# A change to a kernel

A Trainium2 kernel in raw Bass. Each change is traced through the code before it is run; then its result is given, and at the end why.

## The kernel

This version passes the check below. Parts that the changes do not touch are left out, as marked.

~~~python
from contextlib import ExitStack
import concourse.bass as bass
from concourse import mybir
ALU = mybir.AluOpType
ACT = mybir.ActivationFunctionType
F32 = mybir.dt.float32
BF16 = mybir.dt.bfloat16
F16 = mybir.dt.float16
U8 = mybir.dt.uint8
AX_X = mybir.AxisListType.X
P = 128
HD = 8
NJ = 4
NHH = 2
NR = 4
Q = 32
BIG = -float(2 ** 100)
MROW = 24
MSCALE = 256.0
ROUND = 12582912.0
LN_EPS, RMS_EPS, QEPS = 1e-5, 1e-6, 1e-5
QP = 127.0
OFF = 3
NBUF = 3
def xattn_ffn(nc, x, ctx_in, causal, padding, wq, bq, wk, bk, wv, bv, wo, bo, wg, wu, wd, lnw, out):
    B, S, H = x.shape
    I = wg.shape[0]
    KB = H // P
    IB = I // P
    HALF = 512
    NC = I // HALF
    NG = NHH * NJ
    PL = NHH * NR
    SC = float(HD) ** -0.5
    assert S == P and NG * NR * HD == H and PL == 8
    with ExitStack() as ctx:
        def sb(name, shape, dt):
            return ctx.enter_context(nc.sbuf_tensor(name, shape, dt))
        def sem(name):
            return ctx.enter_context(nc.semaphore(name))
        ps_max = ctx.enter_context(nc.psum_tensor("ps_max", [P, 2, HALF], F32))
        ps_exp = ctx.enter_context(nc.psum_tensor("ps_exp", [P, 2, HALF], F32))
        ps_pv = ctx.enter_context(nc.psum_tensor("ps_pv", [P, 2, HALF], F32))
        ps_a = ctx.enter_context(nc.psum_tensor("ps_a", [P, HALF], F32))
        ps_b = ctx.enter_context(nc.psum_tensor("ps_b", [P, HALF], F32))
        X = sb("X", [P, B, H], F32)
        C = sb("C", [P, B, H], F32)
        wq_raw = sb("wq_raw", [P, KB, H], F32)
        wo_raw = sb("wo_raw", [P, KB, H], F32)
        wkv_raw = sb("wkv_raw", [P, H], F32)
        wg_raw = sb("wg_raw", [P, IB * H], F32)
        wu_raw = sb("wu_raw", [P, IB * H], F32)
        wd_raw = sb("wd_raw", [P, KB * I], F32)
        bq_bc = sb("bq_bc", [P, H], F32)
        bkv_bc = sb("bkv_bc", [P, P], F32)
        bo_bc = sb("bo_bc", [P, H], F32)
        lnw_bc = sb("lnw_bc", [P, I], F32)
        causal_u8 = sb("causal_u8", [P, P], U8)
        pad_u8 = sb("pad_u8", [B, P], U8)
        padrow_u8 = sb("padrow_u8", [P, B, P], U8)
# ... lines 61 to 64 left out
        neg_half = sb("neg_half", [P, 8], F32)
# ... lines 66 to 74 left out
        mv1 = sb("mv1", [P, B, 2], F32)
        rs1 = sb("rs1", [P, B], F32)
        var1 = sb("var1", [P, B], F32)
        xn = sb("xn", [P, 2, H], F32)
# ... lines 79 to 84 left out
        QA = sb("QA", [P, NBUF, PL, P], F16)
        KZ = sb("KZ", [P, NBUF, NHH, NJ, P], F16)
        V = sb("V", [P, B, NG, Q], F32)
        mx = sb("mx", [P, 2, NJ, PL], F32)
        mh = sb("mh", [P, 2, NJ * PL], F16)
        mT = sb("mT", [NJ * PL, 2, P], F16)
        PT = sb("PT", [P, 8, HALF], F32)
        OT = sb("OT", [P, NHH, HALF], F32)
# ... lines 93 to 95 left out
        X1 = sb("X1", [P, B, H], F32)
        bn2 = sb("bn2", [P, B, 6], F32)
        mv2 = sb("mv2", [P, B, 2], F32)
        var2 = sb("var2", [P, B], F32)
        rs2 = sb("rs2", [P, B], F32)
        xn2 = sb("xn2", [P, 2, H], F32)
        amx = sb("amx", [P, B], F32)
        sx = sb("sx", [P, B], F32)
        rsx = sb("rsx", [P, B], F32)
        xy = sb("xy", [P, 2, H], F32)
        xq = sb("xq", [P, B, H], BF16)
        wsum = sb("wsum", [P, 3], F32)
        wmean = sb("wmean", [P, 3], F32)
        wscale = sb("wscale", [P, 3], F32)
        junk = sb("junk", [P, IB * H], BF16)
        wg_q = sb("wg_q", [P, IB, H], BF16)
        wu_q = sb("wu_q", [P, IB, H], BF16)
        wd_q = sb("wd_q", [P, KB, I], BF16)
        wgT = sb("wgT", [P, KB, I], BF16)
        wuT = sb("wuT", [P, KB, I], BF16)
        wdT = sb("wdT", [P, IB, H], BF16)
        sg_gate = sb("sg_gate", [P, B], F32)
        su_up = sb("su_up", [P, B], F32)
        xqT = sb("xqT", [P, 2, KB, P], BF16)
        sil = sb("sil", [P, 2, HALF], F32)
        hh_, hw, hy = (raw[:, :].rearrange("p (n i) -> p n i", n=2) for raw in (wg_raw, wu_raw, wd_raw))
        hq = sb("hq", [P, 2, I], BF16)
        hqT = sb("hqT", [P, 2, IB, P], BF16)
        ssq = sb("ssq", [P, B], F32)
        hmx = sb("hmx", [P, B], F32)
        sm = sb("sm", [P, B, 8], F32)
        Y = sb("Y", [P, B, H], F32)
        in_x0, in_x, in_c0, in_c = sem("in_x0"), sem("in_x"), sem("in_c0"), sem("in_c")
        in_wq, in_wkv, in_wo, in_bias, in_mask, in_bo = (sem(n) for n in ("in_wq", "in_wkv", "in_wo", "in_bias", "in_mask", "in_bo"))
        in_ffn = [sem(f"in_ffn{n}") for n in range(3)]
        in_lnw = sem("in_lnw")
# ... lines 132 to 139 left out
        w_ev = sem("w_ev")
        mask_ready = sem("mask_ready")
        stats1 = sem("stats1")
        xn_ready = sem("xn_ready")
        xb_ready = sem("xb_ready")
        a_full, a_free = sem("a_full"), sem("a_free")
        b_full, b_free = sem("b_full"), sem("b_free")
# ... lines 147 to 149 left out
        m_land = [sem("m_land0"), sem("m_land1")]
        exp_full, exp_done = sem("exp_full"), sem("exp_done")
        pv_full, pv_read = sem("pv_full"), sem("pv_read")
        stats2 = sem("stats2")
        xn2_ready = sem("xn2_ready")
        sx_ready = sem("sx_ready")
        xq_ready = sem("xq_ready")
        abs_done = sem("abs_done")
        wsc_ready = sem("wsc_ready")
        w_quant = sem("w_quant")
# ... lines 160 to 162 left out
        g_full, sil_done, u_read = sem("g_full"), sem("sil_done"), sem("u_read")
        h_done = sem("h_done")
        ssq_done = sem("ssq_done")
        sh_ready = sem("sh_ready")
        pw_in, pw_out = sem("pw_in"), sem("pw_out")
        hy_done = sem("hy_done")
        hq_done = sem("hq_done")
        ht_full, ht_free = sem("ht_full"), sem("ht_free")
        o_full, o_free = sem("o_full"), sem("o_free")
        out_done = sem("out_done")
        SLOTS = range(-1, B + 3)
        b_use = {}
        for t in SLOTS:
            for kind, b in (("m", t - 1), ("n0", t - 2), ("o", t - 3), ("n1", t - 2), ("at", t - 2)):
                if 0 <= b < B:
                    b_use[kind, b] = len(b_use)
        def a_use(kind, f):
            return 4 * f + ("xc", "proj", "kt", "qt").index(kind)
        WSLOT = 2
        a_h = ps_a[:, :].bitcast(F16)
        b_h = ps_b[:, :].bitcast(F16)
        block = ctx.enter_context(nc.Block())
        @block.sync
        def _(sp):
            sp.dma_start(X[:, 0, :], x[0, :, :]).then_inc(in_x0, 16)
            sp.dma_start(C[:, 0, :], ctx_in[0, :, :]).then_inc(in_c0, 16)
            sp.dma_start(X[:, 1:B, :], x[1:B, :, :].rearrange("b p h -> p b h")).then_inc(in_x, 16)
            sp.dma_start(C[:, 1:B, :], ctx_in[1:B, :, :].rearrange("b p h -> p b h")).then_inc(in_c, 16)
            sp.dma_start(wo_raw[:, :, :], wo.rearrange("(o p) h -> p o h", p=P)).then_inc(in_wo, 16)
            sp.dma_start(bo_bc[:, :], bo.partition_broadcast(P)).then_inc(in_bo, 16)
            sp.dma_start(wg_raw[:, :].rearrange("p (o h) -> p o h", h=H), wg.rearrange("(o p) h -> p o h", p=P)).then_inc(in_ffn[0], 16)
            sp.dma_start(wu_raw[:, :].rearrange("p (o h) -> p o h", h=H), wu.rearrange("(o p) h -> p o h", p=P)).then_inc(in_ffn[1], 16)
            sp.dma_start(wd_raw[:, :].rearrange("p (o h) -> p o h", h=I), wd.rearrange("(o p) h -> p o h", p=P)).then_inc(in_ffn[2], 16)
            sp.dma_start(lnw_bc[:, :], lnw.partition_broadcast(P)).then_inc(in_lnw, 16)
            for b in range(B):
                sp.wait_ge(b_free, b_use["m", b] + 1)
                for j in range(NJ):
                    sp.dma_start(QA[Q * j + MROW:Q * j + MROW + 1, b % NBUF, :, :],
                                 mT[PL * j:PL * j + PL, b % 2, :]).then_inc(m_land[b % 2], 16)
            for n in range(B):
                sp.wait_ge(o_free, n + 1)
                sp.dma_start(out[n, :, :], Y[:, n, :]).then_inc(out_done, 16)
            sp.wait_ge(out_done, 16 * B)
        @block.gpsimd
        def _(pool):
            g = nc.gpsimd
            steps = [0]
            def after(ins):
                steps[0] += 1
                ins.then_inc(pool_step, 1)
                pool.wait_ge(pool_step, steps[0])
            g.memset(id_f[:, :], 0.0).then_inc(pool_step, 1)
            g.memset(id_h[:, :], 0.0).then_inc(pool_step, 1)
            g.memset(id_b[:, :], 0.0).then_inc(pool_step, 1)
            steps[0] = 3
            pool.wait_ge(pool_step, 3)
            for m in (id_f, id_h, id_b):
                g.affine_select(out=m[:, :], in_=m[:, :], compare_op=ALU.not_equal, fill=1.0, base=0,
# ... lines 221 to 227 left out
            for n in range(2):
                g.memset(k_st[:, n, :, :, MROW:MROW + 1], -MSCALE).then_inc(bufs, 1)
            pool.wait_ge(bufs, 4)
            def norm1_scale(b0, b1):
                pool.wait_ge(stats1, b1)
                after(g.tensor_scalar(var1[:, b0:b1], mv1[:, b0:b1, 1], LN_EPS, None, ALU.add))
                after(g.tensor_tensor(rs1[:, b0:b1], var1[:, b0:b1], neg_half[:, 0:b1 - b0], ALU.pow))
            def norm1(f):
                if f >= 2:
                    pool.wait_ge(a_full, a_use("xc", f - 2) + 1)
                g.tensor_scalar(xn[:, f % 2, :], X[:, f, :], mv1[:, f, 0:1], rs1[:, f:f + 1],
                                ALU.subtract, ALU.mult).then_inc(xn_ready, 1)
            def residual_bias(f):
                if f == 0:
                    pool.wait_ge(in_bo, 16)
                g.tensor_tensor(xb[:, f, :], X[:, f, :], bo_bc[:, :], ALU.add).then_inc(xb_ready, 1)
            def split_k(f):
                pool.wait_ge(a_free, a_use("proj", f) + 1)
                if f >= 2:
                    pool.wait_ge(a_full, a_use("kt", f - 2) + 1)
                dst = k_st[:, f % 2, :, :, :].rearrange("p a j s -> p (a j) s")
                src = kf[:, f % 2, :].rearrange("p (n d) -> p n d", d=HD)
                after(g.tensor_copy(dst[:, :, 0:HD], src))
                g.tensor_copy(dst[:, :, 2 * HD:3 * HD], dst[:, :, 0:HD])
                g.tensor_tensor(dst[:, :, HD:2 * HD], src, dst[:, :, 0:HD], ALU.subtract).then_inc(k_split, 1)
            def split_q(f):
                if f >= 2:
                    pool.wait_ge(a_full, a_use("qt", f - 2) + 1)
                for h in range(NHH):
                    dst = q_st[:, f % 2, NR * h:NR * h + NR, :, :]
                    src = qf[:, f % 2, P * h:P * h + P].rearrange("p (j r d) -> p r j d", j=NJ, r=NR)
                    after(g.tensor_copy(dst[:, :, :, 0:HD], src))
                    g.tensor_copy(dst[:, :, :, HD:2 * HD], dst[:, :, :, 0:HD])
                    g.tensor_tensor(dst[:, :, :, 2 * HD:3 * HD], src, dst[:, :, :, 0:HD], ALU.subtract).then_inc(q_split, 1)
            def half_max(b):
                pool.wait_ge(max_read, 8 * b + 8)
                if b >= 2:
                    pool.wait_ge(b_full, b_use["m", b - 2] + 1)
                g.tensor_scalar(mh[:, b % 2, :], mx[:, b % 2, :, :].rearrange("p j n -> p (j n)"),
                                1.0 / MSCALE, None, ALU.mult).then_inc(m_half, 1)
            def norm2(b):
                pool.wait_ge(stats2, b + 1)
                after(g.tensor_scalar(var2[:, b:b + 1], mv2[:, b, 1:2], LN_EPS, None, ALU.add))
                after(g.tensor_tensor(rs2[:, b:b + 1], var2[:, b:b + 1], neg_half[:, 0:1], ALU.pow))
                g.tensor_scalar(xn2[:, b % 2, :], X1[:, b, :], mv2[:, b, 0:1], rs2[:, b:b + 1],
                                ALU.subtract, ALU.mult).then_inc(xn2_ready, 1)
            def quant_x(b):
                pool.wait_ge(sx_ready, b + 1)
                after(g.tensor_scalar(xy[:, b % 2, :], xn2[:, b % 2, :], rsx[:, b:b + 1], ROUND, ALU.mult, ALU.add))
                g.tensor_scalar(xq[:, b, :], xy[:, b % 2, :], ROUND, None, ALU.subtract).then_inc(xq_ready, 1)
            raws = (wg_raw, wu_raw, wd_raw)
            quants = (wg_q, wu_q, wd_q)
            def quant_w(k, n):
                if n == 0:
                    if k == 0:
                        pool.wait_ge(wsc_ready, 1)
                    after(g.tensor_scalar(raws[k][:, :], raws[k][:, :], wscale[:, k:k + 1], ROUND, ALU.mult, ALU.add))
                elif n == 1:
                    after(g.tensor_scalar(raws[k][:, :], raws[k][:, :], ROUND - 1.0, ROUND + 1.0, ALU.max, ALU.min))
                else:
                    g.tensor_scalar(quants[k][:, :, :].rearrange("p a b -> p (a b)"), raws[k][:, :], ROUND, None,
                                    ALU.subtract).then_inc(w_quant, 1)
            wparts = [(k, n) for k in range(3) for n in range(3)]
            norm1_scale(0, 1)
            norm1(0)
            norm1_scale(1, B)
            for t in SLOTS:
                f = t + 1
                if 0 <= t - 1 < B:
                    half_max(t - 1)
                if f + 1 < B:
                    norm1(f + 1)
                if 0 <= f < B:
                    split_k(f)
                    split_q(f)
                    residual_bias(f)
                if t >= WSLOT:
                    for _ in range(2):
                        if wparts:
                            quant_w(*wparts.pop(0))
                if 0 <= t - 3 < B:
                    norm2(t - 3)
                    quant_x(t - 3)
            assert not wparts
            for n in range(B + 1):
                if n < B:
                    pool.wait_ge(pw_in, n + 1)
                    g.tensor_tensor(sm[:, n, 1:2], sm[:, n, 0:1], neg_half[:, 0:1], ALU.pow).then_inc(pw_out, 1)
                if n >= 1:
                    m = n - 1
                    pool.wait_ge(hy_done, m + 1)
                    if m >= 2:
                        pool.wait_ge(ht_full, m - 1)
                    g.tensor_scalar(hq[:, m % 2, :], hy[:, m % 2, :], ROUND, None, ALU.subtract).then_inc(hq_done, 1)
        @block.scalar
        def _(act):
            a = nc.scalar
            act.dma_start(wq_raw[:, :, :], wq.rearrange("(o p) h -> p o h", p=P)).then_inc(in_wq, 16)
            act.dma_start(wkv_raw[0:P // 2, :], wk).then_inc(in_wkv, 16)
            act.dma_start(wkv_raw[P // 2:P, :], wv).then_inc(in_wkv, 16)
            act.dma_start(bq_bc[:, :], bq.partition_broadcast(P)).then_inc(in_bias, 16)
            act.dma_start(bkv_bc[:, 0:P // 2], bk.partition_broadcast(P)).then_inc(in_bias, 16)
            act.dma_start(bkv_bc[:, P // 2:P], bv.partition_broadcast(P)).then_inc(in_bias, 16)
            act.dma_start(causal_u8[:, :], causal).then_inc(in_mask, 16)
            act.dma_start(pad_u8[:, :], padding).then_inc(in_mask, 16)
            act.dma_start(padrow_u8[:, :, :], padding.partition_broadcast(P)).then_inc(in_mask, 16)
            act.wait_ge(w_tr, 1)
            a.activation(wqT[:, :, :].rearrange("p a b -> p (a b)"), ps_max[:, 0, :], ACT.Copy).then_inc(w_ev, 1)
            act.wait_ge(w_tr, 2)
            a.activation(wkvT[:, :, :].rearrange("p a b -> p (a b)"), ps_max[:, 1, 0:KB * P], ACT.Copy).then_inc(w_ev, 1)
            def evac_xc(f):
                act.wait_ge(a_full, a_use("xc", f) + 1)
                a.activation(xcT[:, :, :].rearrange("p a b -> p (a b)"), ps_a[:, :], ACT.Copy).then_inc(a_free, 1)
            def evac_q(f):
# ... lines 342 to 355 left out
            def evac_at(b):
                act.wait_ge(b_full, b_use["at", b] + 1)
                a.activation(atT[:, :, :].rearrange("p a b -> p (a b)"), ps_b[:, 0:KB * P], ACT.Copy).then_inc(b_free, 1)
            def abs_sum(k):
                act.wait_ge(in_ffn[k], 16)
                if k:
                    act.wait_ge(abs_done, k)
                a.activation(junk[:, :], (wg_raw, wu_raw, wd_raw)[k][:, :], ACT.Abs,
                             accum_out=wsum[:, k:k + 1]).then_inc(abs_done, 1)
            for t in SLOTS:
                f = t + 1
                for i in range(8):
                    if i == 0 and 0 <= f < B:
                        evac_xc(f)
                    e = 8 * (t - 1) + i - OFF
                    if 0 <= e < 8 * B:
# ... lines 372 to 391 left out
            def silu(n, c):
                k = NC * n + c
                act.wait_ge(g_full, k + 1)
                if k >= 2:
                    act.wait_ge(u_read, k - 1)
                a.activation(sil[:, k % 2, :], ps_max[:, k % 2, :], ACT.Silu, scale=sg_gate[:, n:n + 1]).then_inc(sil_done, 1)
            def square(n):
                act.wait_ge(u_read, NC * n + NC)
                act.wait_ge(abs_done, 3 + n)
                a.activation(junk[:, 0:I], hh_[:, n % 2, :], ACT.Square, accum_out=ssq[:, n:n + 1]).then_inc(abs_done, 1)
            def round_h(n):
                act.wait_ge(sh_ready, n + 1)
                if n >= 2:
                    act.wait_ge(hq_done, n - 1)
                a.activation(hy[:, n % 2, :], hw[:, n % 2, :], ACT.Copy, scale=sm[:, n, 5:6], bias=ROUND).then_inc(hy_done, 1)
            for n in range(B + 1):
                if n < B:
                    silu(n, 0)
                    silu(n, 1)
                if n >= 1:
                    round_h(n - 1)
                if n < B:
                    square(n)
        @block.vector
        def _(dve):
            v = nc.vector
            steps = [0]
            def after(ins):
                steps[0] += 1
                ins.then_inc(dve_step, 1)
                dve.wait_ge(dve_step, steps[0])
            def stats_x(b):
                after(v.bn_stats(bn1[:, b, :], X[:, b, :]))
                v.bn_aggr(mv1[:, b, :], bn1[:, b, :]).then_inc(stats1, 1)
            v.memset(V[:, :, :, :].rearrange("p a b c -> p (a b c)"), 0.0).then_inc(vz, 1)
            v.memset(KZ[:, :, :, :, :].rearrange("p a b c d -> p (a b c d)").bitcast(F32), 0.0).then_inc(vz, 1)
            dve.wait_ge(in_x0, 16)
            stats_x(0)
            dve.wait_ge(in_mask, 48)
            after(v.tensor_scalar(causal_b[:, :], causal_u8[:, :], BIG, None, ALU.mult))
            v.tensor_scalar(pad_b[:, :], pad_u8[:, :], BIG, None, ALU.mult).then_inc(cmask, 1)
            v.scalar_tensor_tensor(mask_q[:, :, :], padrow_u8[:, :, :], BIG,
                                   causal_b[:, :].unsqueeze(1).to_broadcast([P, B, P]), ALU.mult, ALU.add).then_inc(mask_ready, 1)
            dve.wait_ge(vz, 2)
            v.memset(V[:, :, :, HD:HD + 1], 1.0).then_inc(vz, 1)
# ... lines 437 to 442 left out
            def max_bank(n):
                b, pl = n // 8, n % 8
                dve.wait_ge(max_full, n + 1)
                if pl == 0 and b >= 2:
                    dve.wait_ge(m_half, b - 1)
                v.reduce_max(mx[:, b % 2, :, pl], ps_max[:, n % 2, :].rearrange("p (j k) -> p j k", j=NJ), AX_X).then_inc(max_read, 1)
            def weight_scales():
                after(v.tensor_scalar(wmean[:, :], ps_b[:, 256:259], 1.0 / (I * H), QEPS, ALU.mult, ALU.max))
                v.reciprocal(wscale[:, :], wmean[:, :]).then_inc(wsc_ready, 1)
            def evac_m(b):
                dve.wait_ge(b_full, b_use["m", b] + 1)
                if b == WSLOT - 1:
                    weight_scales()
                if b >= 2:
                    dve.wait_ge(m_land[b % 2], 64 * (b // 2))
                v.tensor_copy(mT[:, b % 2, :], b_h[0:NJ * PL, 0:P]).then_inc(b_free, 1)
            def normalise(b, h):
                dve.wait_ge(b_full, b_use[("n0", "n1")[h], b] + 1)
                src = ps_b[:, :].rearrange("p (r j c) -> p r j c", r=NR, j=NJ)
                after(v.reciprocal(rden[:, h, :, :], src[:, :, :, HD]))
                v.tensor_tensor(at[:, b % 2, P * h:P * h + P].rearrange("p (j r d) -> p r j d", j=NJ, r=NR),
                                src[:, :, :, 0:HD],
                                rden[:, h, :, :].unsqueeze(3).to_broadcast([P, NR, NJ, HD]), ALU.mult).then_inc(b_free, 1)
# ... lines 466 to 474 left out
            def evac_k(f):
                dve.wait_ge(a_full, a_use("kt", f) + 1)
                if f >= NBUF:
                    dve.wait_ge(exp_full, 8 * (f - NBUF) + 8)
                for j in range(NJ):
                    rows = slice(Q * j, Q * j + Q)
                    last = v.tensor_copy(KZ[rows, f % NBUF, :, j, :],
                                         a_h[rows, 0:NHH * P].rearrange("p (a k) -> p a k", a=NHH))
                last.then_inc(a_free, 1)
            def residual(b):
                dve.wait_ge(b_full, b_use["o", b] + 1)
                dve.wait_ge(xb_ready, b + 1)
                v.tensor_tensor(X1[:, b, :], ps_b[:, 0:H], xb[:, b, :], ALU.add).then_inc(b_free, 1)
                dve.wait_ge(b_free, b_use["o", b] + 1)
                after(v.bn_stats(bn2[:, b, :], X1[:, b, :]))
                v.bn_aggr(mv2[:, b, :], bn2[:, b, :]).then_inc(stats2, 1)
            def scale_x(b):
                dve.wait_ge(xn2_ready, b + 1)
                after(v.tensor_reduce(amx[:, b:b + 1], xn2[:, b % 2, :], AX_X, ALU.max, apply_absolute_value=True))
                after(v.tensor_scalar(sx[:, b:b + 1], amx[:, b:b + 1], QEPS, 1.0 / QP, ALU.max, ALU.mult))
                v.reciprocal(rsx[:, b:b + 1], sx[:, b:b + 1]).then_inc(sx_ready, 1)
            for t in SLOTS:
                f = t + 1
                for i in range(8):
                    n = 8 * t + i
                    if 0 <= n < 8 * B:
                        max_bank(n)
                    if i == 0 and t == -1:
                        dve.wait_ge(in_x, 16)
                        for b in range(1, B):
                            stats_x(b)
                    if i == 0 and 0 <= t - 1 < B:
                        evac_m(t - 1)
                    if i == 1 and 0 <= t - 2 < B:
# ... lines 509 to 514 left out
                        evac_k(f)
                    if i == 5 and 0 <= t - 2 < B:
                        normalise(t - 2, 1)
                    if i == 6 and 0 <= t - 3 < B:
                        scale_x(t - 3)
            for n in range(3):
                dve.wait_ge(t_full, 2 * n + 2)
                dst = (wgT[:, 1, :], wuT[:, 1, :], wdT[:, IB // 2:IB, :].rearrange("p a b -> p (a b)"))[n]
                v.tensor_copy(dst, (ps_max, ps_exp, ps_pv)[n][:, 1, :].bitcast(BF16)).then_inc(t_dve, 1)
            dve.wait_ge(sx_ready, B)
            after(v.tensor_scalar(sg_gate[:, :], sx[:, :], wmean[:, 0:1], None, ALU.mult))
            after(v.tensor_scalar(su_up[:, :], sx[:, :], wmean[:, 1:2], None, ALU.mult))
            dve.wait_ge(in_lnw, 16)
            def evac_xq(n):
                dve.wait_ge(x_full, n + 1)
                v.tensor_copy(xqT[:, n % 2, :, :].rearrange("p a b -> p (a b)"),
                              ps_a[:, :].bitcast(BF16)[:, 0:KB * P]).then_inc(x_free, 1)
            def gate_up(n, c):
                k = NC * n + c
                dve.wait_ge(sil_done, k + 1)
                if c == 0 and n >= 2:
                    dve.wait_ge(abs_done, 3 + n - 1)
                    dve.wait_ge(h_done, n - 1)
                v.tensor_tensor(hh_[:, n % 2, HALF * c:HALF * c + HALF], ps_exp[:, k % 2, :], sil[:, k % 2, :],
                                ALU.mult).then_inc(u_read, 1)
            def weigh(n):
                dve.wait_ge(u_read, NC * n + NC)
                if n >= 2:
                    dve.wait_ge(hy_done, n - 1)
                after(v.tensor_tensor(hw[:, n % 2, :], hh_[:, n % 2, :], lnw_bc[:, :], ALU.mult))
                v.tensor_reduce(hmx[:, n:n + 1], hw[:, n % 2, :], AX_X, ALU.max, apply_absolute_value=True).then_inc(h_done, 1)
                dve.wait_ge(h_done, n + 1)
            def scale_h(n):
                s = lambda k: sm[:, n, k:k + 1]
                su = su_up[:, n:n + 1]
                dve.wait_ge(abs_done, 3 + n + 1)
                after(v.tensor_scalar(s(2), su, su, 1.0 / I, ALU.mult, ALU.mult))
                after(v.tensor_scalar(s(3), ssq[:, n:n + 1], s(2), RMS_EPS, ALU.mult, ALU.add))
                v.tensor_copy(s(0), s(3)).then_inc(pw_in, 1)
                after(v.tensor_scalar(s(6), hmx[:, n:n + 1], su, None, ALU.mult))
                dve.wait_ge(pw_out, n + 1)
                after(v.tensor_scalar(s(7), s(6), s(1), QEPS, ALU.mult, ALU.max))
                after(v.tensor_scalar(s(4), s(7), 1.0 / QP, None, ALU.mult))
                after(v.reciprocal(s(7), s(4)))
                after(v.tensor_scalar(s(2), s(7), su, s(1), ALU.mult, ALU.mult))
                v.tensor_copy(s(5), s(2)).then_inc(sh_ready, 1)
                after(v.tensor_scalar(s(6), s(4), wmean[:, 2:3], None, ALU.mult))
            def evac_h(n):
                dve.wait_ge(ht_full, n + 1)
                v.tensor_copy(hqT[:, n % 2, :, :].rearrange("p a b -> p (a b)"), ps_pv[:, 0, :].bitcast(BF16)).then_inc(ht_free, 1)
            def result(n):
                dve.wait_ge(o_full, n + 1)
                v.scalar_tensor_tensor(Y[:, n, :], ps_pv[:, 1, 0:H], sm[:, n, 6:7], X1[:, n, :], ALU.mult, ALU.add).then_inc(o_free, 1)
            evac_xq(0)
            for n in range(B + 2):
                if n + 1 < B:
                    evac_xq(n + 1)
                if 0 <= n - 2:
                    evac_h(n - 2)
                if n < B:
                    gate_up(n, 0)
                    gate_up(n, 1)
                    weigh(n)
                    scale_h(n)
                if 0 <= n - 2:
                    result(n - 2)
        @block.tensor
        def _(pe):
            T = nc.tensor
# ... lines 584 to 628 left out
            def b_ready(kind, b):
                if b_use[kind, b]:
                    pe.wait_ge(b_free, b_use[kind, b])
# ... lines 632 to 666 left out
            def exp_scores(e):
                b, gi = e // 8, e % 8
                bf = b % NBUF
                h, j = gi // NJ, gi % NJ
                if gi == 0:
                    pe.wait_ge(m_land[b % 2], 64 * (b // 2 + 1))
                if e >= 2:
                    pe.wait_ge(exp_done, e - 1)
                dst = ps_exp[:, e % 2, :]
# ... lines 676 to 728 left out
                        T.transpose(tb[:, P:P + B], pad_b[:, :], id_b[0:B, 0:B]).then_inc(w_tr, 1)
            pe.wait_ge(max_read, 8 * B)
            for k in range(KB):
                pe.wait_ge(w_quant, 1)
                for o in range(IB):
                    last = T.transpose(ps_max[:, k, :].bitcast(BF16)[:, P * o:P * o + P], wg_q[:, o, P * k:P * k + P], id_b[:, :])
                last.then_inc(t_full, 1)
            pe.wait_ge(exp_done, 8 * B)
            for k in range(KB):
                pe.wait_ge(w_quant, 2)
                for o in range(IB):
                    last = T.transpose(ps_exp[:, k, :].bitcast(BF16)[:, P * o:P * o + P], wu_q[:, o, P * k:P * k + P], id_b[:, :])
                last.then_inc(t_full, 1)
            pe.wait_ge(pv_read, 2 * B)
            for half in range(2):
                pe.wait_ge(w_quant, 3)
                for i in range(IB // 2):
                    for o in range(KB):
                        last = T.transpose(ps_pv[:, half, :].bitcast(BF16)[:, H * i + P * o:H * i + P * o + P],
# ... lines 748 to 756 left out
            def gate_up(n, c):
                k = NC * n + c
                if c == 0:
                    pe.wait_ge(x_free, n + 1)
                if k >= 2:
                    pe.wait_ge(u_read, k - 1)
                if n == 0:
                    pe.wait_ge(t_act, 2)
                    pe.wait_ge(t_dve, 2)
                cols = slice(HALF * c, HALF * c + HALF)
                for kb in range(KB):
                    mm(ps_max[:, k % 2, :], xqT[:, n % 2, kb, :], wgT[:, kb, cols], start=(kb == 0), stop=(kb == KB - 1))
                for kb in range(KB):
                    last = mm(ps_exp[:, k % 2, :], xqT[:, n % 2, kb, :], wuT[:, kb, cols], start=(kb == 0), stop=(kb == KB - 1))
                last.then_inc(g_full, 1)
# ... lines 772 to 800 left out
_INS = ["x", "ctx_2048", "mask_SxS2_bc0", "mask_BxS2_bk0", "L0_xattn_Wq", "L0_xattn_bq", "L0_xattn_Wk", "L0_xattn_bk",
        "L0_xattn_Wv", "L0_xattn_bv", "L0_xattn_Wo", "L0_xattn_bo", "L0_ffn_w_gate", "L0_ffn_w_up", "L0_ffn_w_down",
        "L0_ffn_ln_weight"]
def kernel(**inputs):
# ... lines 805 to 810 left out
    for name in _INS:
        a = _np.ascontiguousarray(inputs[name])
        arrays[f"in_{name}"] = a
        args.append(nc.dram_tensor(f"in_{name}", a.shape, _mybir.dt.from_np(a.dtype), kind="ExternalInput").ap())
    o = nc.dram_tensor("out_0", inputs["x"].shape, _mybir.dt.float32, kind="ExternalOutput").ap()
# ... lines 816 to 819 left out
~~~

## The check

Each version is built for the chip and then run in the instruction-level simulator with its race detector on. The run must end, and the outputs must be finite and agree with the reference within bounds. A version can fail by a data race, a semaphore race, a deadlock, NaN or inf, wrong values, a read of memory that it has not written, or a refusal by the build. The simulator fills memory that was never written with NaN and refuses most reads of bytes that still belong to an earlier tile. The race detector takes semaphore waits and drains, with what follows from them, as order. Queue order serves between TensorE's matmuls and transposes, except in the row-tile case below; on another engine it does not order a compute instruction's write after an earlier compute instruction's read, whatever the distance. It also counts as data races, when nothing orders them, two engines on one PSUM bank and 32-partition quadrant, reads included; two matmuls from different row tiles of one tiling mode into one bank and quadrant; and two Pool instructions in which different Q7 cores both read or both write the same 16 partitions, the cores being counted from each operand's start partition. A wait on an engine's compute instruction covers its earlier compute instructions. Most reads of SBUF or PSUM bytes last written under another tensor's name are refused, padding included.

## Change 1, to the kernel above

~~~diff
--- before.py
+++ after.py
@@ -116,6 +116,7 @@
         wdT = sb("wdT", [P, IB, H], BF16)
         sg_gate = sb("sg_gate", [P, B], F32)
         su_up = sb("su_up", [P, B], F32)
+        su_sq = sb("su_sq", [P, B], F32)
         xqT = sb("xqT", [P, 2, KB, P], BF16)
         sil = sb("sil", [P, 2, HALF], F32)
         hh_, hw, hy = (raw[:, :].rearrange("p (n i) -> p n i", n=2) for raw in (wg_raw, wu_raw, wd_raw))
@@ -140,6 +141,11 @@
         w_ev = sem("w_ev")
         mask_ready = sem("mask_ready")
         stats1 = sem("stats1")
+        rs1_ready = sem("rs1_ready")
+        rs2_ready = sem("rs2_ready")
+        w_round = sem("w_round")
+        w_clip = sem("w_clip")
+        hw_done = sem("hw_done")
         xn_ready = sem("xn_ready")
         xb_ready = sem("xb_ready")
         a_full, a_free = sem("a_full"), sem("a_free")
@@ -151,8 +157,6 @@
         exp_full, exp_done = sem("exp_full"), sem("exp_done")
         pv_full, pv_read = sem("pv_full"), sem("pv_read")
         stats2 = sem("stats2")
-        xn2_ready = sem("xn2_ready")
-        sx_ready = sem("sx_ready")
         xq_ready = sem("xq_ready")
         abs_done = sem("abs_done")
         wsc_ready = sem("wsc_ready")
@@ -178,6 +182,16 @@
                     b_use[kind, b] = len(b_use)
         def a_use(kind, f):
             return 4 * f + ("xc", "proj", "kt", "qt").index(kind)
+        WP = 1024
+        NWP = 3 * IB * H // WP
+        def wpart(n, quantised=False):
+            k, c = divmod(n, NWP // 3)
+            cols = slice(WP * c, WP * c + WP)
+            if quantised:
+                return (wg_q, wu_q, wd_q)[k][:, :, :].rearrange("p a b -> p (a b)")[:, cols]
+            return (wg_raw, wu_raw, wd_raw)[k][:, cols]
+        def w_slot(n):
+            return WSLOT + n
         WSLOT = 2
         a_h = ps_a[:, :].bitcast(F16)
         b_h = ps_b[:, :].bitcast(F16)
@@ -188,17 +202,13 @@
             sp.dma_start(C[:, 0, :], ctx_in[0, :, :]).then_inc(in_c0, 16)
             sp.dma_start(X[:, 1:B, :], x[1:B, :, :].rearrange("b p h -> p b h")).then_inc(in_x, 16)
             sp.dma_start(C[:, 1:B, :], ctx_in[1:B, :, :].rearrange("b p h -> p b h")).then_inc(in_c, 16)
-            sp.dma_start(wo_raw[:, :, :], wo.rearrange("(o p) h -> p o h", p=P)).then_inc(in_wo, 16)
-            sp.dma_start(bo_bc[:, :], bo.partition_broadcast(P)).then_inc(in_bo, 16)
             sp.dma_start(wg_raw[:, :].rearrange("p (o h) -> p o h", h=H), wg.rearrange("(o p) h -> p o h", p=P)).then_inc(in_ffn[0], 16)
             sp.dma_start(wu_raw[:, :].rearrange("p (o h) -> p o h", h=H), wu.rearrange("(o p) h -> p o h", p=P)).then_inc(in_ffn[1], 16)
             sp.dma_start(wd_raw[:, :].rearrange("p (o h) -> p o h", h=I), wd.rearrange("(o p) h -> p o h", p=P)).then_inc(in_ffn[2], 16)
-            sp.dma_start(lnw_bc[:, :], lnw.partition_broadcast(P)).then_inc(in_lnw, 16)
             for b in range(B):
                 sp.wait_ge(b_free, b_use["m", b] + 1)
-                for j in range(NJ):
-                    sp.dma_start(QA[Q * j + MROW:Q * j + MROW + 1, b % NBUF, :, :],
-                                 mT[PL * j:PL * j + PL, b % 2, :]).then_inc(m_land[b % 2], 16)
+                sp.dma_start(QA[MROW:P:Q, b % NBUF, :, :],
+                             mT[:, b % 2, :]).then_inc(m_land[b % 2], 16)
             for n in range(B):
                 sp.wait_ge(o_free, n + 1)
                 sp.dma_start(out[n, :, :], Y[:, n, :]).then_inc(out_done, 16)
@@ -211,6 +221,13 @@
                 steps[0] += 1
                 ins.then_inc(pool_step, 1)
                 pool.wait_ge(pool_step, steps[0])
+            g.dma_start(causal_u8[:, :], causal).then_inc(in_mask, 16)
+            g.dma_start(pad_u8[:, :], padding).then_inc(in_mask, 16)
+            g.dma_start(padrow_u8[:, :, :], padding.partition_broadcast(P)).then_inc(in_mask, 16)
+            g.dma_start(bq_bc[:, :], bq.partition_broadcast(P)).then_inc(in_bias, 16)
+            g.dma_start(bkv_bc[:, 0:P // 2], bk.partition_broadcast(P)).then_inc(in_bias, 16)
+            g.dma_start(bkv_bc[:, P // 2:P], bv.partition_broadcast(P)).then_inc(in_bias, 16)
+            g.dma_start(bo_bc[:, :], bo.partition_broadcast(P)).then_inc(in_bo, 16)
             g.memset(id_f[:, :], 0.0).then_inc(pool_step, 1)
             g.memset(id_h[:, :], 0.0).then_inc(pool_step, 1)
             g.memset(id_b[:, :], 0.0).then_inc(pool_step, 1)
@@ -231,12 +248,7 @@
             def norm1_scale(b0, b1):
                 pool.wait_ge(stats1, b1)
                 after(g.tensor_scalar(var1[:, b0:b1], mv1[:, b0:b1, 1], LN_EPS, None, ALU.add))
-                after(g.tensor_tensor(rs1[:, b0:b1], var1[:, b0:b1], neg_half[:, 0:b1 - b0], ALU.pow))
-            def norm1(f):
-                if f >= 2:
-                    pool.wait_ge(a_full, a_use("xc", f - 2) + 1)
-                g.tensor_scalar(xn[:, f % 2, :], X[:, f, :], mv1[:, f, 0:1], rs1[:, f:f + 1],
-                                ALU.subtract, ALU.mult).then_inc(xn_ready, 1)
+                g.tensor_tensor(rs1[:, b0:b1], var1[:, b0:b1], neg_half[:, 0:b1 - b0], ALU.pow).then_inc(rs1_ready, 1)
             def residual_bias(f):
                 if f == 0:
                     pool.wait_ge(in_bo, 16)
@@ -265,72 +277,52 @@
                     pool.wait_ge(b_full, b_use["m", b - 2] + 1)
                 g.tensor_scalar(mh[:, b % 2, :], mx[:, b % 2, :, :].rearrange("p j n -> p (j n)"),
                                 1.0 / MSCALE, None, ALU.mult).then_inc(m_half, 1)
-            def norm2(b):
+            def norm2_scale(b):
                 pool.wait_ge(stats2, b + 1)
                 after(g.tensor_scalar(var2[:, b:b + 1], mv2[:, b, 1:2], LN_EPS, None, ALU.add))
-                after(g.tensor_tensor(rs2[:, b:b + 1], var2[:, b:b + 1], neg_half[:, 0:1], ALU.pow))
-                g.tensor_scalar(xn2[:, b % 2, :], X1[:, b, :], mv2[:, b, 0:1], rs2[:, b:b + 1],
-                                ALU.subtract, ALU.mult).then_inc(xn2_ready, 1)
-            def quant_x(b):
-                pool.wait_ge(sx_ready, b + 1)
-                after(g.tensor_scalar(xy[:, b % 2, :], xn2[:, b % 2, :], rsx[:, b:b + 1], ROUND, ALU.mult, ALU.add))
-                g.tensor_scalar(xq[:, b, :], xy[:, b % 2, :], ROUND, None, ALU.subtract).then_inc(xq_ready, 1)
-            raws = (wg_raw, wu_raw, wd_raw)
-            quants = (wg_q, wu_q, wd_q)
-            def quant_w(k, n):
-                if n == 0:
-                    if k == 0:
-                        pool.wait_ge(wsc_ready, 1)
-                    after(g.tensor_scalar(raws[k][:, :], raws[k][:, :], wscale[:, k:k + 1], ROUND, ALU.mult, ALU.add))
-                elif n == 1:
-                    after(g.tensor_scalar(raws[k][:, :], raws[k][:, :], ROUND - 1.0, ROUND + 1.0, ALU.max, ALU.min))
-                else:
-                    g.tensor_scalar(quants[k][:, :, :].rearrange("p a b -> p (a b)"), raws[k][:, :], ROUND, None,
-                                    ALU.subtract).then_inc(w_quant, 1)
-            wparts = [(k, n) for k in range(3) for n in range(3)]
+                g.tensor_tensor(rs2[:, b:b + 1], var2[:, b:b + 1], neg_half[:, 0:1], ALU.pow).then_inc(rs2_ready, 1)
+            def clip_w(n):
+                pool.wait_ge(w_round, n + 1)
+                g.tensor_scalar(wpart(n), wpart(n), ROUND - 1.0, ROUND + 1.0, ALU.max, ALU.min).then_inc(w_clip, 1)
             norm1_scale(0, 1)
-            norm1(0)
-            norm1_scale(1, B)
             for t in SLOTS:
                 f = t + 1
                 if 0 <= t - 1 < B:
                     half_max(t - 1)
-                if f + 1 < B:
-                    norm1(f + 1)
                 if 0 <= f < B:
                     split_k(f)
                     split_q(f)
                     residual_bias(f)
-                if t >= WSLOT:
-                    for _ in range(2):
-                        if wparts:
-                            quant_w(*wparts.pop(0))
+                if t == -1:
+                    norm1_scale(1, B)
+                    g.dma_start(lnw_bc[:, :], lnw.partition_broadcast(P)).then_inc(in_lnw, 16)
                 if 0 <= t - 3 < B:
-                    norm2(t - 3)
-                    quant_x(t - 3)
-            assert not wparts
+                    norm2_scale(t - 3)
+                for n in range(NWP):
+                    if w_slot(n) == t:
+                        clip_w(n)
+            def weigh(n):
+                pool.wait_ge(u_read, NC * n + NC)
+                if n == 0:
+                    pool.wait_ge(in_lnw, 16)
+                if n >= 2:
+                    pool.wait_ge(hy_done, n - 1)
+                g.tensor_tensor(hw[:, n % 2, :], hh_[:, n % 2, :], lnw_bc[:, :], ALU.mult).then_inc(hw_done, 1)
+            def power(n):
+                pool.wait_ge(pw_in, n + 1)
+                g.tensor_tensor(sm[:, n, 1:2], sm[:, n, 0:1], neg_half[:, 0:1], ALU.pow).then_inc(pw_out, 1)
             for n in range(B + 1):
+                if n >= 1:
+                    power(n - 1)
                 if n < B:
-                    pool.wait_ge(pw_in, n + 1)
-                    g.tensor_tensor(sm[:, n, 1:2], sm[:, n, 0:1], neg_half[:, 0:1], ALU.pow).then_inc(pw_out, 1)
-                if n >= 1:
-                    m = n - 1
-                    pool.wait_ge(hy_done, m + 1)
-                    if m >= 2:
-                        pool.wait_ge(ht_full, m - 1)
-                    g.tensor_scalar(hq[:, m % 2, :], hy[:, m % 2, :], ROUND, None, ALU.subtract).then_inc(hq_done, 1)
+                    weigh(n)
         @block.scalar
         def _(act):
             a = nc.scalar
             act.dma_start(wq_raw[:, :, :], wq.rearrange("(o p) h -> p o h", p=P)).then_inc(in_wq, 16)
             act.dma_start(wkv_raw[0:P // 2, :], wk).then_inc(in_wkv, 16)
             act.dma_start(wkv_raw[P // 2:P, :], wv).then_inc(in_wkv, 16)
-            act.dma_start(bq_bc[:, :], bq.partition_broadcast(P)).then_inc(in_bias, 16)
-            act.dma_start(bkv_bc[:, 0:P // 2], bk.partition_broadcast(P)).then_inc(in_bias, 16)
-            act.dma_start(bkv_bc[:, P // 2:P], bv.partition_broadcast(P)).then_inc(in_bias, 16)
-            act.dma_start(causal_u8[:, :], causal).then_inc(in_mask, 16)
-            act.dma_start(pad_u8[:, :], padding).then_inc(in_mask, 16)
-            act.dma_start(padrow_u8[:, :, :], padding.partition_broadcast(P)).then_inc(in_mask, 16)
+            act.dma_start(wo_raw[:, :, :], wo.rearrange("(o p) h -> p o h", p=P)).then_inc(in_wo, 16)
             act.wait_ge(w_tr, 1)
             a.activation(wqT[:, :, :].rearrange("p a b -> p (a b)"), ps_max[:, 0, :], ACT.Copy).then_inc(w_ev, 1)
             act.wait_ge(w_tr, 2)
@@ -362,9 +354,21 @@
                     act.wait_ge(abs_done, k)
                 a.activation(junk[:, :], (wg_raw, wu_raw, wd_raw)[k][:, :], ACT.Abs,
                              accum_out=wsum[:, k:k + 1]).then_inc(abs_done, 1)
+            def round_w(n):
+                k = n // (NWP // 3)
+                act.wait_ge(wsc_ready, 1)
+                a.activation(wpart(n), wpart(n), ACT.Copy, scale=wscale[:, k:k + 1], bias=ROUND).then_inc(w_round, 1)
+            def ternary_w(n):
+                act.wait_ge(w_clip, n + 1)
+                a.activation(wpart(n, True), wpart(n), ACT.Copy, bias=-ROUND).then_inc(w_quant, 1)
             for t in SLOTS:
                 f = t + 1
                 for i in range(8):
+                    for n in range(NWP):
+                        if t == w_slot(n) and i == 2:
+                            round_w(n)
+                        if t == w_slot(n) and i == 7:
+                            ternary_w(n)
                     if i == 0 and 0 <= f < B:
                         evac_xc(f)
                     e = 8 * (t - 1) + i - OFF
@@ -403,15 +407,21 @@
                 act.wait_ge(sh_ready, n + 1)
                 if n >= 2:
                     act.wait_ge(hq_done, n - 1)
-                a.activation(hy[:, n % 2, :], hw[:, n % 2, :], ACT.Copy, scale=sm[:, n, 5:6], bias=ROUND).then_inc(hy_done, 1)
-            for n in range(B + 1):
+                a.activation(hy[:, n % 2, :], hw[:, n % 2, :], ACT.Copy, scale=sm[:, n, 4:5], bias=ROUND).then_inc(hy_done, 1)
+            def evac_h(n):
+                act.wait_ge(ht_full, n + 1)
+                a.activation(hqT[:, n % 2, :, :].rearrange("p a b -> p (a b)"), ps_pv[:, 0, :].bitcast(BF16),
+                             ACT.Copy).then_inc(ht_free, 1)
+            for n in range(B + 2):
                 if n < B:
                     silu(n, 0)
                     silu(n, 1)
-                if n >= 1:
-                    round_h(n - 1)
+                if n - 2 >= 0:
+                    evac_h(n - 2)
                 if n < B:
                     square(n)
+                if 0 <= n - 1 < B:
+                    round_h(n - 1)
         @block.vector
         def _(dve):
             v = nc.vector
@@ -423,10 +433,17 @@
             def stats_x(b):
                 after(v.bn_stats(bn1[:, b, :], X[:, b, :]))
                 v.bn_aggr(mv1[:, b, :], bn1[:, b, :]).then_inc(stats1, 1)
+            def norm1(f):
+                dve.wait_ge(rs1_ready, 1 if f == 0 else 2)
+                if f >= 2:
+                    dve.wait_ge(a_full, a_use("xc", f - 2) + 1)
+                v.tensor_scalar(xn[:, f % 2, :], X[:, f, :], mv1[:, f, 0:1], rs1[:, f:f + 1],
+                                ALU.subtract, ALU.mult).then_inc(xn_ready, 1)
             v.memset(V[:, :, :, :].rearrange("p a b c -> p (a b c)"), 0.0).then_inc(vz, 1)
             v.memset(KZ[:, :, :, :, :].rearrange("p a b c d -> p (a b c d)").bitcast(F32), 0.0).then_inc(vz, 1)
             dve.wait_ge(in_x0, 16)
             stats_x(0)
+            norm1(0)
             dve.wait_ge(in_mask, 48)
             after(v.tensor_scalar(causal_b[:, :], causal_u8[:, :], BIG, None, ALU.mult))
             v.tensor_scalar(pad_b[:, :], pad_u8[:, :], BIG, None, ALU.mult).then_inc(cmask, 1)
@@ -454,7 +471,7 @@
                 if b == WSLOT - 1:
                     weight_scales()
                 if b >= 2:
-                    dve.wait_ge(m_land[b % 2], 64 * (b // 2))
+                    dve.wait_ge(m_land[b % 2], 16 * (b // 2))
                 v.tensor_copy(mT[:, b % 2, :], b_h[0:NJ * PL, 0:P]).then_inc(b_free, 1)
             def normalise(b, h):
                 dve.wait_ge(b_full, b_use[("n0", "n1")[h], b] + 1)
@@ -488,21 +505,21 @@
                 dve.wait_ge(b_free, b_use["o", b] + 1)
                 after(v.bn_stats(bn2[:, b, :], X1[:, b, :]))
                 v.bn_aggr(mv2[:, b, :], bn2[:, b, :]).then_inc(stats2, 1)
-            def scale_x(b):
-                dve.wait_ge(xn2_ready, b + 1)
-                after(v.tensor_reduce(amx[:, b:b + 1], xn2[:, b % 2, :], AX_X, ALU.max, apply_absolute_value=True))
+            def quant_x(b):
+                dve.wait_ge(rs2_ready, b + 1)
+                y = xn2[:, b % 2, :]
+                after(v.tensor_scalar(y, X1[:, b, :], mv2[:, b, 0:1], rs2[:, b:b + 1], ALU.subtract, ALU.mult))
+                after(v.tensor_reduce(amx[:, b:b + 1], y, AX_X, ALU.max, apply_absolute_value=True))
                 after(v.tensor_scalar(sx[:, b:b + 1], amx[:, b:b + 1], QEPS, 1.0 / QP, ALU.max, ALU.mult))
-                v.reciprocal(rsx[:, b:b + 1], sx[:, b:b + 1]).then_inc(sx_ready, 1)
+                after(v.reciprocal(rsx[:, b:b + 1], sx[:, b:b + 1]))
+                after(v.tensor_scalar(xy[:, b % 2, :], y, rsx[:, b:b + 1], ROUND, ALU.mult, ALU.add))
+                v.tensor_scalar(xq[:, b, :], xy[:, b % 2, :], ROUND, None, ALU.subtract).then_inc(xq_ready, 1)
             for t in SLOTS:
                 f = t + 1
                 for i in range(8):
                     n = 8 * t + i
                     if 0 <= n < 8 * B:
                         max_bank(n)
-                    if i == 0 and t == -1:
-                        dve.wait_ge(in_x, 16)
-                        for b in range(1, B):
-                            stats_x(b)
                     if i == 0 and 0 <= t - 1 < B:
                         evac_m(t - 1)
                     if i == 1 and 0 <= t - 2 < B:
@@ -515,16 +532,21 @@
                         evac_k(f)
                     if i == 5 and 0 <= t - 2 < B:
                         normalise(t - 2, 1)
-                    if i == 6 and 0 <= t - 3 < B:
-                        scale_x(t - 3)
+                    if i == 4 and 0 <= t - 3 < B:
+                        quant_x(t - 3)
+                    if i == 4 and t == -1:
+                        dve.wait_ge(in_x, 16)
+                        for b in range(1, B):
+                            stats_x(b)
+                    if i == 6 and f + 1 < B:
+                        norm1(f + 1)
             for n in range(3):
                 dve.wait_ge(t_full, 2 * n + 2)
                 dst = (wgT[:, 1, :], wuT[:, 1, :], wdT[:, IB // 2:IB, :].rearrange("p a b -> p (a b)"))[n]
                 v.tensor_copy(dst, (ps_max, ps_exp, ps_pv)[n][:, 1, :].bitcast(BF16)).then_inc(t_dve, 1)
-            dve.wait_ge(sx_ready, B)
             after(v.tensor_scalar(sg_gate[:, :], sx[:, :], wmean[:, 0:1], None, ALU.mult))
             after(v.tensor_scalar(su_up[:, :], sx[:, :], wmean[:, 1:2], None, ALU.mult))
-            dve.wait_ge(in_lnw, 16)
+            after(v.scalar_tensor_tensor(su_sq[:, :], su_up[:, :], 1.0 / I, su_up[:, :], ALU.mult, ALU.mult))
             def evac_xq(n):
                 dve.wait_ge(x_full, n + 1)
                 v.tensor_copy(xqT[:, n % 2, :, :].rearrange("p a b -> p (a b)"),
@@ -534,50 +556,50 @@
                 dve.wait_ge(sil_done, k + 1)
                 if c == 0 and n >= 2:
                     dve.wait_ge(abs_done, 3 + n - 1)
-                    dve.wait_ge(h_done, n - 1)
+                    dve.wait_ge(hw_done, n - 1)
                 v.tensor_tensor(hh_[:, n % 2, HALF * c:HALF * c + HALF], ps_exp[:, k % 2, :], sil[:, k % 2, :],
                                 ALU.mult).then_inc(u_read, 1)
-            def weigh(n):
-                dve.wait_ge(u_read, NC * n + NC)
-                if n >= 2:
-                    dve.wait_ge(hy_done, n - 1)
-                after(v.tensor_tensor(hw[:, n % 2, :], hh_[:, n % 2, :], lnw_bc[:, :], ALU.mult))
+            def h_max(n):
+                dve.wait_ge(hw_done, n + 1)
                 v.tensor_reduce(hmx[:, n:n + 1], hw[:, n % 2, :], AX_X, ALU.max, apply_absolute_value=True).then_inc(h_done, 1)
-                dve.wait_ge(h_done, n + 1)
+            def mean_square(n):
+                dve.wait_ge(abs_done, 3 + n + 1)
+                v.tensor_scalar(sm[:, n, 0:1], ssq[:, n:n + 1], su_sq[:, n:n + 1], RMS_EPS, ALU.mult, ALU.add).then_inc(pw_in, 1)
             def scale_h(n):
                 s = lambda k: sm[:, n, k:k + 1]
                 su = su_up[:, n:n + 1]
-                dve.wait_ge(abs_done, 3 + n + 1)
-                after(v.tensor_scalar(s(2), su, su, 1.0 / I, ALU.mult, ALU.mult))
-                after(v.tensor_scalar(s(3), ssq[:, n:n + 1], s(2), RMS_EPS, ALU.mult, ALU.add))
-                v.tensor_copy(s(0), s(3)).then_inc(pw_in, 1)
-                after(v.tensor_scalar(s(6), hmx[:, n:n + 1], su, None, ALU.mult))
+                dve.wait_ge(h_done, n + 1)
+                after(v.tensor_scalar(s(2), hmx[:, n:n + 1], su, 1.0 / QP, ALU.mult, ALU.mult))
                 dve.wait_ge(pw_out, n + 1)
-                after(v.tensor_scalar(s(7), s(6), s(1), QEPS, ALU.mult, ALU.max))
-                after(v.tensor_scalar(s(4), s(7), 1.0 / QP, None, ALU.mult))
-                after(v.reciprocal(s(7), s(4)))
-                after(v.tensor_scalar(s(2), s(7), su, s(1), ALU.mult, ALU.mult))
-                v.tensor_copy(s(5), s(2)).then_inc(sh_ready, 1)
-                after(v.tensor_scalar(s(6), s(4), wmean[:, 2:3], None, ALU.mult))
-            def evac_h(n):
-                dve.wait_ge(ht_full, n + 1)
-                v.tensor_copy(hqT[:, n % 2, :, :].rearrange("p a b -> p (a b)"), ps_pv[:, 0, :].bitcast(BF16)).then_inc(ht_free, 1)
+                after(v.tensor_scalar(s(5), s(2), s(1), QEPS / QP, ALU.mult, ALU.max))
+                after(v.reciprocal(s(3), s(5)))
+                v.tensor_scalar(s(4), s(3), su, s(1), ALU.mult, ALU.mult).then_inc(sh_ready, 1)
+                after(v.tensor_scalar(s(6), s(5), wmean[:, 2:3], None, ALU.mult))
+            def integers_h(n):
+                dve.wait_ge(hy_done, n + 1)
+                if n >= 2:
+                    dve.wait_ge(ht_full, n - 1)
+                v.tensor_scalar(hq[:, n % 2, :], hy[:, n % 2, :], ROUND, None, ALU.subtract).then_inc(hq_done, 1)
             def result(n):
                 dve.wait_ge(o_full, n + 1)
                 v.scalar_tensor_tensor(Y[:, n, :], ps_pv[:, 1, 0:H], sm[:, n, 6:7], X1[:, n, :], ALU.mult, ALU.add).then_inc(o_free, 1)
             evac_xq(0)
-            for n in range(B + 2):
+            for n in range(B + 3):
+                if 0 <= n - 2 < B:
+                    integers_h(n - 2)
                 if n + 1 < B:
                     evac_xq(n + 1)
-                if 0 <= n - 2:
-                    evac_h(n - 2)
+                if 0 <= n - 1 < B:
+                    mean_square(n - 1)
                 if n < B:
                     gate_up(n, 0)
+                if 0 <= n - 1 < B:
+                    h_max(n - 1)
+                    scale_h(n - 1)
+                if n < B:
                     gate_up(n, 1)
-                    weigh(n)
-                    scale_h(n)
-                if 0 <= n - 2:
-                    result(n - 2)
+                if 0 <= n - 3:
+                    result(n - 3)
         @block.tensor
         def _(pe):
             T = nc.tensor
@@ -669,7 +691,7 @@
                 bf = b % NBUF
                 h, j = gi // NJ, gi % NJ
                 if gi == 0:
-                    pe.wait_ge(m_land[b % 2], 64 * (b // 2 + 1))
+                    pe.wait_ge(m_land[b % 2], 16 * (b // 2 + 1))
                 if e >= 2:
                     pe.wait_ge(exp_done, e - 1)
                 dst = ps_exp[:, e % 2, :]
@@ -729,19 +751,19 @@
                         T.transpose(tb[:, P:P + B], pad_b[:, :], id_b[0:B, 0:B]).then_inc(w_tr, 1)
             pe.wait_ge(max_read, 8 * B)
             for k in range(KB):
-                pe.wait_ge(w_quant, 1)
+                pe.wait_ge(w_quant, NWP // 3)
                 for o in range(IB):
                     last = T.transpose(ps_max[:, k, :].bitcast(BF16)[:, P * o:P * o + P], wg_q[:, o, P * k:P * k + P], id_b[:, :])
                 last.then_inc(t_full, 1)
             pe.wait_ge(exp_done, 8 * B)
             for k in range(KB):
-                pe.wait_ge(w_quant, 2)
+                pe.wait_ge(w_quant, 2 * NWP // 3)
                 for o in range(IB):
                     last = T.transpose(ps_exp[:, k, :].bitcast(BF16)[:, P * o:P * o + P], wu_q[:, o, P * k:P * k + P], id_b[:, :])
                 last.then_inc(t_full, 1)
             pe.wait_ge(pv_read, 2 * B)
             for half in range(2):
-                pe.wait_ge(w_quant, 3)
+                pe.wait_ge(w_quant, NWP)
                 for i in range(IB // 2):
                     for o in range(KB):
                         last = T.transpose(ps_pv[:, half, :].bitcast(BF16)[:, H * i + P * o:H * i + P * o + P],
~~~

### Trace

**1. The hunks, in order.**
- `su_sq` [P, B] F32 is new.
- Semaphores `rs1_ready`, `rs2_ready`, `w_round`, `w_clip`, `hw_done` are new. `xn2_ready` and `sx_ready` go.
- `WP`, `NWP`, `wpart`, `w_slot` cut the raw weights into column parts.
- SP: `wo`, `bo`, `lnw` loads leave. Four copies of `mT` into `QA` become one, adding 16 to `m_land` instead of 64.
- Pool: mask, bias and `lnw` loads arrive. Normalising, rounding and `hq` leave. `clip_w`, `weigh`, `power` remain.
- ACT: `wo` load, `round_w`, `ternary_w`, `evac_h` arrive. `round_h` takes `sm` column 4.
- DVE: `norm1`, `quant_x`, `h_max`, `mean_square`, `integers_h` arrive, and the FFN loop has B + 3 trips.
- PE: constants of the `m_land` and `w_quant` waits.

**2. Sizes.** `NG * NR * HD == H` gives 8·4·8 = 256, so KB = 2. `gate_up` runs c = 0 and 1, and `ps_pv` half holds IB·P bf16 in 2 KiB, so IB = 8 and I = 1024. Then `IB * H` = 2048 and `NWP` = 6, two parts per matrix. `divmod(n, 2)` gives columns 0:1024 and 1024:2048, which cover each matrix. `su_sq` is only 4·B bytes.

**3. Are all six parts emitted?** `w_slot` runs 2 to 7 and `SLOTS` ends at B + 2, so B ≥ 5 is needed. The old `assert not wparts` (nine parts, two a slot from slot 2) forces only B ≥ 4. B comes from `x.shape`, which is not printed. At B = 4 the sixth part would be missing and `wait_ge(w_quant, NWP)` would never pass. Nothing printed says that B is 4, so this stays a residual risk.

**4. The single copy.** `QA[MROW:P:Q, ...]` names partitions 24, 56, 88, 120, each with 8·128 elements. `mT[:, b % 2, :]` has 32·128. Both are 4096 F16, and order matches: row 8j + n goes to partition 32j + 24, plane n. That equals the four old copies. The Trainium skill's DMA page says that partitions come from dim 0 only. Does either side step partitions later? The destination steps 32 partitions in dim 0, the source one partition in dim 0. As written both are sound; whether the builder reshapes the source, the lines do not show.

**5. `m_land` counts.** b = 0 and b = 2 share a semaphore: 16, then 32. PE waits `16 * (b // 2 + 1)`: 16 at b = 0, 32 at b = 2. `evac_m(2)` waits 16 before rewriting `mT` slot 0, and copy 2 is issued only after that evacuation. No two copies can fill one count.

**6. Moved loads.** `in_mask` and `in_bias` still reach 48 in total, and the mask wait is for all 48. `in_bo` is awaited by Pool in `residual_bias`. `in_lnw` is awaited in `weigh(0)`, the new reader. No load casts, so each queue is legal.

**7. `norm1` on DVE.** `stats_x(0)` raises `stats1`, Pool's `norm1_scale(0, 1)` raises `rs1_ready` to 1, and DVE goes on. That chain also orders `mv1`. At t = -1, i = 4, the other statistics are made; Pool then runs `norm1_scale(1, B)` after `split_q(0)`, and `norm1(1)` at i = 6 waits for 2. Can these block each other? Pool's `split_k(0)` needs projection 0, which precedes `evac_k(0)` and does not need those statistics. For f ≥ 2, `a_full` at `a_use("xc", f - 2) + 1` protects `xn`. The PE position of `xc_T`, and the remaining `bufs` increments, are left out.

**8. `quant_x`.** `residual` makes X1 and `stats2`; Pool's `norm2_scale` answers with `rs2_ready`. `b_use` puts "o" before "n1", and "n1" is taken at i = 5, so residual precedes it. Pool gets there after `split_q(f)`, which needs only earlier work. Every intermediate is under `after`. The last read of `xy` by `xq` is not, but trip b + 2 performs five `after` waits before rewriting `xy`, and a wait covers earlier instructions. Dropping `sx_ready` loses nothing: `sx` is written under `after` on the same engine.

**9. Weight parts.** DVE's `weight_scales` at t = 2, i = 0 raises `wsc_ready`; ACT `round_w(0)` waits for it at i = 2; Pool clips after `w_round` 1; ACT `ternary_w(0)` waits `w_clip` 1 at i = 7. Does Pool reach the clip? It first waits for `stats2` from this slot's residual, before i = 5, and ACT's wait for the clip, at i = 7, stands behind its work through i = 6. The last part gives `w_quant` 6. PE waits 2, 4, 6, matching `NWP // 3`, `2 * NWP // 3`, `NWP`. The Copy form with pointer scale and immediate bias is the one `round_h` uses. The skill gives ScalarE as fp32 FMA, so adding ROUND rounds to an integer; only near-ties can differ from two roundings.

**10. Reused raw buffers.** `hh_`, `hw`, `hy` alias the three raws. ACT reads all by `ternary_w`; PE waits `w_quant` 6 before `gate_up`; `g_full`, `sil_done`, `u_read` then carry that order to DVE and Pool, and `sh_ready` to ACT. The overwrites are ordered.

**11. FFN rotation.** Trip 0: gate and up, then Pool `weigh(0)`, ACT `square(0)`. Trip 1: `mean_square(0)`, Pool `power(0)`, `h_max(0)`, `scale_h(0)`, then ACT `round_h(0)`. Trip 2: `integers_h(0)`, PE transpose, ACT `evac_h(0)` after silu 2. Trip 3: `result(0)`. The last trip, B + 2, gives `result(B - 1)`; `integers_h` stops at B - 1.

Buffers: `gate_up(2, 0)` waits `abs_done` 4 (square 0) and `hw_done` 1 (weigh 0) before rewriting `hh_`. `weigh(2)` waits `hy_done` 1, which follows `h_max(0)` through `sh_ready`. `round_h(2)` waits `hq_done` 1. `integers_h(2)` waits `ht_full` 1. All close.

**12. PE's unseen tail.** `evac_h(n - 2)` now follows silu n, and `result(n - 3)` follows gate n. If PE placed `down(n - 2)` before `gate_up(n)`, it would block. Lines for `h_T`, `down` and the loop order are left out; no cycle is shown.

**13. Formula and PSUM.** `s(5)` = max(hmx·su·r/127, QEPS/127), the old `s(4)`. `s(4)` = su·r divided by it, the old `s(5)`, and `round_h` reads column 4. `s(6)` uses `s(5)`. `su_sq` = su²/I. ACT's `evac_h` reads `ps_pv` bank 0, DVE's `result` bank 1, so no bank conflict between them. Pool touches no PSUM.

**14. Weighing.** No printed line fails. The riskiest new access is `clip_w` in place between two ACT passes, closed by `pool.wait_ge(w_round, n + 1)` and `act.wait_ge(w_clip, n + 1)`. What remains is a hang from B = 4 or from PE's unseen order. The forecast is a pass.

Verdict before the run: it passes the check (chance of passing: 77 in 100).

### Result

The version passed the check.

## Why change 1 passed

A near version was refused by the build:

~~~text
AssertionError: Cannot rearrange SBTensorHandle or PSumTensorHandle across different partitions
  line 838, in kernel: xattn_ffn(nc, *args, o)
  line 199, in xattn_ffn: @block.sync
  line 211, in _: mT[:, b % 2, :].rearrange("(j n) q -> j n q", j=NJ)).then_inc(m_land[b % 2], 16)
~~~

From that version to this one:

~~~diff
--- before.py
+++ after.py
@@ -209,5 +209,5 @@
                 sp.wait_ge(b_free, b_use["m", b] + 1)
                 sp.dma_start(QA[MROW:P:Q, b % NBUF, :, :],
-                             mT[:, b % 2, :].rearrange("(j n) q -> j n q", j=NJ)).then_inc(m_land[b % 2], 16)
+                             mT[:, b % 2, :]).then_inc(m_land[b % 2], 16)
             for n in range(B):
                 sp.wait_ge(o_free, n + 1)
~~~

The place that could most easily have broken is the merged copy into `QA`. Its destination `QA[MROW:P:Q, b % NBUF, :, :]` covers 4 partitions of 8·128 = 1024 elements; its source `mT[:, b % 2, :]` covers 32 partitions of 128. Both hold 4096, and in row order source row 8j + n becomes plane n of partition 32j + 24, as the four old copies did. Leaving the source unreshaped keeps it legal.

The near version differed only by `.rearrange("(j n) q -> j n q", j=NJ)` on that source. It splits the partition axis in two, and the build stopped: "Cannot rearrange SBTensorHandle or PSumTensorHandle across different partitions". The deciding rule is in that message. The Trainium skill's DMA page gives the hazard behind it: the DGE takes the partition from dim 0 only, so a later dim that steps whole partitions mis-addresses. Here the partition steps of both sides stay in dim 0.

With one copy per b, each adds 16 instead of 64, and both readers follow: DVE waits `16 * (b // 2)`, PE `16 * (b // 2 + 1)`. Copy b + 2 is issued only after `evac_m(b + 2)` has waited for copy b, so two copies never share a count. The chip was not run.

The trace in hindsight. The forecast was right. Step 4 decided it by leaving the source whole, and step 5 closed the counts.

Step 8 is false in "performs five `after` waits before rewriting `xy`": four precede it (`y`, `amx`, `sx`, `rsx`); the fifth is the rewrite. Step 9 is false for part 0 in "It first waits for `stats2`": at t = 2, `0 <= t - 3` fails, so `norm2_scale` first runs at t = 3. Step 1 is false in listing `weigh` among what remains on Pool: the diff moves it there from DVE. None of these changes the verdict.

The pass settles step 3's doubt: a missing sixth part would hang PE, so B is at least 5. It also settles step 12's doubt over PE's order and step 4's over the builder. Steps 7, 8 and 12 leaned on left-out placements.

To carry over. When several SBUF copies are merged into one DMA, check that each side steps partitions in dim 0 alone and that no rearrange splits the partition axis. Then recount the semaphore increment against every wait on it.
